# A change to a kernel

A Trainium2 kernel in raw Bass. Each change is traced through the code before it is run; then its result is given, and at the end why.

## The inputs

From the reference program:

~~~python
kernel_name = 'mk_gnn_ffn_d4_gnn_r16_923d71'
~~~

The reference program's inputs, by name, type and shape:

~~~text
x: float32 [625, 512]
src: int32 [10000]
dst: int32 [10000]
edge_attr_128: float32 [10000, 128]
node_vec1: float32 [625, 1]
L0_gnn_eps: float32 []
L0_gnn_W1: float32 [512, 1024]
L0_gnn_b1: float32 [1024]
L0_gnn_g1: float32 [1024]
L0_gnn_be1: float32 [1024]
L0_gnn_W2: float32 [1024, 512]
L0_gnn_b2: float32 [512]
L0_gnn_g2: float32 [512]
L0_gnn_be2: float32 [512]
L0_ffn_router_w: float32 [512, 8]
L0_ffn_w1: float32 [8, 512, 128]
L0_ffn_b1: float32 [8, 128]
L0_ffn_w2: float32 [8, 128, 512]
L0_ffn_b2: float32 [8, 512]
L0_ffn_gamma: float32 [8, 512]
L0_ffn_beta: float32 [8, 512]
L1_gnn_We: float32 [3, 128, 512]
L1_gnn_be: float32 [3, 512]
L1_gnn_eps: float32 [3]
L1_gnn_W1: float32 [3, 512, 512]
L1_gnn_b1: float32 [3, 512]
L1_gnn_W2: float32 [3, 512, 512]
L1_gnn_b2: float32 [3, 512]
L1_gnn_gamma: float32 [3, 512]
L1_gnn_beta: float32 [3, 512]
L1_gnn_Wf: float32 [512, 512]
L1_gnn_bf: float32 [512]
L1_ffn_w_gating: float32 [512, 6]
L1_ffn_gamma: float32 [512]
L1_ffn_w1: float32 [6, 512, 128]
L1_ffn_w2: float32 [6, 128, 512]
L2_gnn_f_w1: float32 [64, 16]
L2_gnn_f_b1: float32 [16]
L2_gnn_f_w2: float32 [16, 16]
L2_gnn_f_b2: float32 [16]
L2_gnn_s1_w: float32 [4, 16, 512]
L2_gnn_s1_b: float32 [4, 512]
L2_gnn_b1_w: float32 [4, 16, 512]
L2_gnn_b1_b: float32 [4, 512]
L2_gnn_wq: float32 [4, 512, 512]
L2_gnn_bq: float32 [4, 512]
L2_gnn_wk: float32 [4, 512, 512]
L2_gnn_bk: float32 [4, 512]
L2_gnn_wv: float32 [4, 512, 512]
L2_gnn_bv: float32 [4, 512]
L2_gnn_wo: float32 [4, 512, 512]
L2_gnn_bo: float32 [4, 512]
L2_gnn_s2_w: float32 [4, 16, 512]
L2_gnn_s2_b: float32 [4, 512]
L2_gnn_b2_w: float32 [4, 16, 512]
L2_gnn_b2_b: float32 [4, 512]
L2_gnn_m_w1: float32 [4, 512, 512]
L2_gnn_m_b1: float32 [4, 512]
L2_gnn_m_w2: float32 [4, 512, 512]
L2_gnn_m_b2: float32 [4, 512]
L2_ffn_router_w: float32 [64, 512]
L2_ffn_bias_corr: float32 [64]
L2_ffn_Wg: float32 [64, 512, 160]
L2_ffn_Wu: float32 [64, 512, 160]
L2_ffn_Wd: float32 [64, 160, 512]
L2_ffn_sWg: float32 [512, 512]
L2_ffn_sWu: float32 [512, 512]
L2_ffn_sWd: float32 [512, 512]
L3_gnn_W1: float32 [512, 512]
L3_gnn_b1: float32 [512]
L3_gnn_W2: float32 [512, 512]
L3_gnn_b2: float32 [512]
L3_ffn_gate_w: float32 [512, 8]
L3_ffn_gate_b: float32 [8]
L3_ffn_w1: float32 [8, 512, 1024]
L3_ffn_b1: float32 [8, 1024]
L3_ffn_w2: float32 [8, 1024, 512]
L3_ffn_b2: float32 [8, 512]
~~~

## The kernel

This version passes the check below. Parts that the changes do not touch are left out, as marked.

~~~python
import concourse.bass as bass
from concourse import mybir
from contextlib import ExitStack
F32 = mybir.dt.float32
BF16 = mybir.dt.bfloat16
I32 = mybir.dt.int32
U32 = mybir.dt.uint32
ALU = mybir.AluOpType
ACT = mybir.ActivationFunctionType
AX = mybir.AxisListType
N, E, D = 625, 10000, 512
R = 125
T = N // R
EC = E // R
HF = 313
NP = 2 * HF
KD = D // 128
NSLOT = 84
SLOT_UNROLL = 4
# ... lines 20 to 24 left out
    def mark(self, ins):
        ins.then_inc(self.sem, 1)
        self.n += 1
# ... lines 28 to 34 left out
        self.readers, self.sems, self.slots = readers, sems, slots
# ... lines 36 to 47 left out
def matmul_rows(nc, out, lhs, rhs, nk):
    for k in range(nk):
        last = nc.tensor.matmul(out, lhs(k), rhs(k), start=(k == 0), stop=(k == nk - 1))
    return last
def matmul_columns(nc, slot, m, lhs, rhs, nk):
    for k in range(nk):
        for a in range(2):
            last = nc.tensor.matmul(slot[0:m, a, 0:HF], lhs(k), rhs(k)[:, a * HF:(a + 1) * HF],
                                    start=(k == 0), stop=(k == nk - 1))
    return last
class Program:
# ... lines 59 to 63 left out
    def sems(self, *names):
        return [self.ctx.enter_context(self.nc.semaphore(n)) for n in names]
def layer_norm_dve(nc, dve, b, chain, s, src, dst, eps_col=0, pre=None):
# ... lines 67 to 72 left out
    nc.vector.tensor_copy(b.var[0:R, 0:T], b.mv[0:R, :, 1]).then_inc(s["stats_ready"], 1)
# ... lines 74 to 81 left out
def transposes_pe(nc, pe, b, s, src, ready, banks=(6, 7), identity=None):
    for t in range(T):
        if ready is not None:
            pe.wait_ge(ready, t + 1)
        if t >= 2:
            pe.wait_ge(s["xt_ready"], t - 1)
        for k in range(KD):
            last = nc.tensor.transpose(b.ps[:, banks[t % 2], k * R:(k + 1) * R],
                                       src[:, t, k * 128:(k + 1) * 128], b.ident[0:R, 0:R])
        last.then_inc(s["transposed"], 1)
def transposes_act(nc, act, b, s, dst, banks=(6, 7)):
    for t in range(T):
        act.wait_ge(s["transposed"], t + 1)
        nc.scalar.activation(dst[:, :, t * R:(t + 1) * R],
                             b.ps[:, banks[t % 2], 0:KD * R].rearrange("p (k n) -> p k n", k=KD),
                             ACT.Copy).then_inc(s["xt_ready"], 1)
def semaphores(p, tag, *names):
    ctx = ExitStack()
    by_name = {n: ctx.enter_context(p.nc.semaphore(f"{tag}_{n}")) for n in names}
    p.open.append((ctx, by_name))
    return by_name
# ... lines 103 to 112 left out
def wait_positive(engine, sem, value):
    if not (isinstance(value, int) and value <= 0):
        engine.wait_ge(sem, value)
# ... lines 116 to 148 left out
def count_block(nc, p, b, A):
    s = semaphores(p, "count", "src_hot", "dst_hot", "counted", "copied")
    ps = b.ps
    U = 4
    with nc.Block(no_gpsimd_drain=True) as block:
# ... lines 154 to 178 left out
        def _(pe):
            for n, (s0, ns) in enumerate(passes):
                def column(i, u, start, stop):
                    j = n * EC + i * U + u
                    pe.wait_ge(s["dst_hot"], j + 1)
                    for q in range(ns):
                        for a in range(2):
                            last = nc.tensor.matmul(ps[0:R, 2 * q + a, 0:HF], b.src_hot[0:R, u, q * R:(q + 1) * R],
# ... lines 187 to 197 left out
def slots_block(nc, p, b, A, table):
    s = semaphores(p, "slots", "chain", "tiles_hot", "summed", "payload", "initial", "initial_in", "reloaded")
    scattered, = p.sems("slots_scattered")
    NB = T
    with nc.Block() as block:
# ... lines 203 to 220 left out
        def _(pe):
            pe.wait_ge(s["tiles_hot"], 1)
            hot = b.tile_hot[0:R, :, :].rearrange("p k j -> p (k j)")
# ... lines 224 to 227 left out
        def _(dve):
# ... lines 229 to 231 left out
            ge, hot = b.tile_ge[0:R, :, :], b.tile_hot[0:R, :, :]
# ... lines 233 to 288 left out
def attributes_block(nc, p, b, A):
    s = semaphores(p, "attr", "slot_begun", "idx_copied", "transposed", "stored")
    arrived = p.sems("attr_in0", "attr_in1", "attr_in2", "attr_in3")
    U = SLOT_UNROLL
    turns = NSLOT // U
    with nc.Block() as block:
        @block.gpsimd
        def _(pool):
            def turn(i, first):
                for u in range(U):
                    t = i * U + u
                    if not first:
                        pool.wait_ge(arrived[u], 16 * i)
                    nc.gpsimd.tensor_copy(b.gather_idx[u][:, :], b.slot_edge[:, bass.ds(t, 1)])\
                        .then_inc(s["idx_copied"], 1)
                    pool.wait_ge(s["idx_copied"], t + 1)
                    pool.sem_inc(s["slot_begun"], 1)
                    if not first:
                        pool.wait_ge(s["transposed"], t - U + 1)
                        pool.sem_inc(s["slot_begun"], 1)
                    nc.gpsimd.indirect_dma_start(
                        b.gathered[u][:, 0:128], None, A["edge_attr_128"],
                        bass.IndirectOffsetOnAxis(ap=b.gather_idx[u][:, 0:1], axis=0)).then_inc(arrived[u], 16)
# ... lines 312 to 315 left out
        def _(pe):
            def turn(i):
                for u in range(U):
                    t = i * U + u
                    pe.wait_ge(arrived[u], 16 * (i + 1))
                    wait_positive(pe, s["stored"], t - 1)
                    nc.tensor.transpose(b.ps[:, u % 2, 0:128], b.gathered[u][:, 0:128], b.ident[:, :])\
                        .then_inc(s["transposed"], 1)
# ... lines 324 to 334 left out
def l0_gnn_block(nc, p, b, A):
    s = semaphores(p, "g0", "chain", "loaded", "stats_ready", "std_ready", "xn_ready", "eps_ready", "cnt_ready",
# ... lines 337 to 341 left out
    C = b.col_of
    with nc.Block(no_gpsimd_drain=True) as block:
        @block.sync
        def _(sp):
            sp.dma_start(b.eps_col[0:R, :], A["L0_gnn_eps"].partition_broadcast(R)).then_inc(s["eps_ready"], 16)
# ... lines 347 to 349 left out
        def _(pool):
            for t in range(T):
                pool.wait_ge(s["xn_ready"], t + 1)
# ... lines 353 to 355 left out
        def _(dve):
# ... lines 357 to 359 left out
            dve.wait_ge(s["eps_ready"], 16)
# ... lines 361 to 380 left out
            for t in range(T):
                dve.wait_ge(s["out_t"], t + 1)
                dve.wait_ge(s["sum_ready"], t + 1)
                v.tensor_tensor(b.X[0:R, t, :], b.H[0:R, t, :], b.ps[0:R, t % 4, :], ALU.add).then_inc(s["dve"], 1)
        @block.tensor
        def _(pe):
            for m in range(H2):
                if m == 0:
                    pe.wait_ge(s["xn_ready"], T)
                    pe.wait_ge(s["cnt_ready"], T)
                ring.acquire(pe, m)
                matmul_columns(nc, b.slot(ring.slot(m)), 128, lambda k: b.XN[0:R, k, m * 128:(m + 1) * 128],
                               lambda k: b.P[0:R, k, :], T).then_inc(s["mm"], 1)
            pe.wait_ge(s["loaded"], 32)
            for m in range(H1):
# ... lines 396 to 398 left out
                matmul_columns(nc, b.slot(ring.slot(H2 + m)), 128, lambda k: W1[:, k, m * 128:(m + 1) * 128],
                               lambda k: b.XT[:, k, :], KD).then_inc(s["mm"], 1)
            pe.wait_ge(s["bn_done"], H1)
            for m in range(H2):
                ring.acquire(pe, H2 + H1 + m)
                matmul_columns(nc, b.slot(ring.slot(H2 + H1 + m)), 128, lambda k: W2[:, k, m * 128:(m + 1) * 128],
                               lambda k: b.HT[:, k, :], H1).then_inc(s["mm"], 1)
            pe.wait_ge(s["bn_done"], H1 + H2)
            for t in range(T):
                if t >= 4:
                    pe.wait_ge(s["dve"], t - 3)
                for k in range(KD):
                    last = nc.tensor.transpose(b.ps[0:R, t % 4, k * 128:(k + 1) * 128],
                                               b.QT[:, k, t * R:(t + 1) * R], b.ident[:, :])
                last.then_inc(s["out_t"], 1)
        @block.scalar
        def _(act):
            layer_norm_act(nc, act, b, s, b.eps5[0:R, :])
            for m in range(H2):
                act.wait_ge(s["mm"], m + 1)
                nc.scalar.activation(halves(b.XT[:, m, :]), b.slot(ring.slot(m))[:, :, 0:HF], ACT.Copy)\
                    .then_inc(s["act"], 1)
            for m in range(H1 + H2):
                j = H2 + m
                act.wait_ge(s["mm"], j + 1)
                buf, mm, col = (b.HT, m, C["b1"] + m) if m < H1 else (b.QT, m - H1, C["b2"] + m - H1)
                if m == H1:
                    act.wait_ge(s["mm"], j + 1)
                nc.scalar.activation(halves(buf[:, mm, :]), b.slot(ring.slot(j))[:, :, 0:HF], ACT.Identity,
                                     bias=b.cols[:, col:col + 1]).then_inc(s["act"], 1)
                if m == H1 - 1 or m == H1 + H2 - 1:
# ... lines 430 to 435 left out
                    for q in range(nm):
                        nc.scalar.activation(buf[:, q, :], buf[:, q, :], ACT.Relu, scale=b.bn_scale[:, q:q + 1],
                                             bias=b.bn_bias[:, q:q + 1]).then_inc(s["bn_done"], 1)
def experts_top2(nc, dve, act_unused, c, b, logits, out, s, count):
# ... lines 440 to 449 left out
    for t in range(T):
        c.mark(v.tensor_scalar(b.gate_hot[0:R, t, 0:8], b.iota[0:R, 0:8], b.top_idxf[0:R, t, 0:1], None,
                               ALU.is_equal))
    c.wait()
    for t in range(T):
        c.mark(v.scalar_tensor_tensor(b.gate_hot[0:R, t, 0:8], b.iota[0:R, 0:8], b.top_idxf[0:R, t, 1:2],
                                      b.gate_hot[0:R, t, 0:8], ALU.is_equal, ALU.add))
# ... lines 457 to 467 left out
def l0_ffn_block(nc, p, b, A):
    s = semaphores(p, "f0", "chain", "loaded", "stats_ready", "std_ready", "xn_ready", "transposed", "xt_ready",
             "logits", "logits_copied", "logits_shifted", "gates_exp", "gates_ready", "gates_t", "gt_ready", "beta_mm", "beta_added",
             "hidden_mm", "hidden_ready", "y_mm", "y_read", "var_ready", "std_e", "affine", "normed", "scaled", "added")
# ... lines 472 to 476 left out
    S = [b.H[0:R, :, :], b.V[0:R, :, :], b.P[0:R, :, 0:D]]
    C = b.col_of["f0b1"]
    with nc.Block(no_gpsimd_drain=True) as block:
# ... lines 480 to 488 left out
        def _(dve):
            c = Chain(dve, s["chain"])
            v = nc.vector
            layer_norm_dve(nc, dve, b, c, s, b.X[0:R, :, :], b.XN[0:R, :, :])
# ... lines 493 to 502 left out
            def statistics(e):
                sb = S[e % 3]
                for t in range(T):
                    j = e * T + t
                    if e >= 3:
                        dve.wait_ge(s["added"], T * (e - 3) + t + 1)
                    dve.wait_ge(s["y_mm"], j + 1)
                    v.tensor_tensor(sb[:, t, :], b.XN[0:R, t, :], b.ps[0:R, 4 + j % 4, :], ALU.add)\
# ... lines 511 to 530 left out
            def accumulate(e):
                for t in range(T):
# ... lines 533 to 535 left out
                    if e:
                        dve.wait_ge(s["added"], T * (e - 1) + t + 1)
                    v.tensor_tensor(b.X[0:R, t, :], b.X[0:R, t, :], S[e % 3][:, t, :], ALU.add)\
                        .then_inc(s["added"], 1)
# ... lines 540 to 554 left out
        def _(pe):
            transposes_pe(nc, pe, b, s, b.XN[0:R, :, :], s["xn_ready"])
            pe.wait_ge(s["xt_ready"], T)
            pe.wait_ge(s["loaded"], 96)
            for t in range(T):
                last = matmul_rows(nc, b.ps[0:R, 5, t * 8:(t + 1) * 8], lambda k: b.XT[:, k, t * R:(t + 1) * R],
                                   lambda k: b.router[:, k * 8:(k + 1) * 8], KD)
            last.then_inc(s["logits"], 1)
            def hidden(e):
                if e >= 2:
                    pe.wait_ge(s["hidden_ready"], e - 1)
                matmul_columns(nc, b.slot(e % 2), 128, lambda k: W1[:, e, k, :], lambda k: b.XT[:, k, :], KD)\
# ... lines 567 to 570 left out
            for t in range(T):
                last = nc.tensor.transpose(b.ps[0:8, 6 + t // 4, (t % 4) * 128:(t % 4) * 128 + R],
                                           b.gates[0:R, t, 0:8], b.ident[0:R, 0:R])
            last.then_inc(s["gates_t"], 1)
# ... lines 575 to 591 left out
                        .then_inc(s["y_mm"], 1)
                if e + 2 < NE:
                    hidden(e + 2)
        @block.scalar
        def _(act):
            layer_norm_act(nc, act, b, s, b.eps5[0:R, :])
            transposes_act(nc, act, b, s, b.XT)
            for e in range(2):
                act.wait_ge(s["hidden_mm"], e + 1)
                nc.scalar.activation(halves(b.HT[:, e, :]), b.slot(e % 2)[:, :, 0:HF], ACT.Relu,
                                     bias=b.cols[:, C + e:C + e + 1]).then_inc(s["hidden_ready"], 1)
            experts_top2_act(nc, act, b, s)
            act.wait_ge(s["gates_t"], 1)
            gt = b.GT[0:8, 0:4 * R].rearrange("p (t n) -> p t n", t=4)
            nc.scalar.activation(gt, b.ps[0:8, 6, :].rearrange("p (t n) -> p t n", t=4)[:, :, 0:R], ACT.Copy)\
                .then_inc(s["gt_ready"], 1)
            nc.scalar.activation(b.GT[0:8, 4 * R:N], b.ps[0:8, 7, 0:R], ACT.Copy).then_inc(s["gt_ready"], 1)
            for e in range(NE):
                act.wait_ge(s["var_ready"], e + 1)
                if e:
                    act.wait_ge(s["affine"], e)
                nc.scalar.activation(b.std[0:R, 0:T], b.var[0:R, 0:T], ACT.Sqrt, bias=b.eps6[0:R, :])\
                    .then_inc(s["std_e"], 1)
                if e + 2 < NE:
                    act.wait_ge(s["hidden_mm"], e + 3)
                    nc.scalar.activation(halves(b.HT[:, e + 2, :]), b.slot(e % 2)[:, :, 0:HF], ACT.Relu,
                                         bias=b.cols[:, C + e + 2:C + e + 3]).then_inc(s["hidden_ready"], 1)
                act.wait_ge(s["affine"], e + 1)
                for t in range(T):
                    nc.scalar.activation(S[e % 3][:, t, :], S[e % 3][:, t, :], ACT.Identity,
                                         scale=b.aff[0:R, e % 2, 0, t:t + 1], bias=b.aff[0:R, e % 2, 1, t:t + 1])\
                        .then_inc(s["normed"], 1)
def l1_gnn_blocks(nc, p, b, A, hb):
    s0 = semaphores(p, "g1s", "chain", "stats_ready", "std_ready", "xn_ready")
    with nc.Block(no_gpsimd_drain=True) as block:
        @block.vector
        def _(dve):
            layer_norm_dve(nc, dve, b, Chain(dve, s0["chain"]), s0, b.X[0:R, :, :], b.H[0:R, :, :])
# ... lines 630 to 646 stand in the diff
            def _(sp):
                for x in sm.values():
                    sp.sem_clear(x)
                sp.dma_start(b.RB[:, 0:2048], A["L1_gnn_rows"][bass.ds(layer, 1), :].rearrange("a n -> (a n)")
                             .partition_broadcast(128)).then_inc(se["vectors"], 16)
# ... lines 652 to 720 stand in the diff
                c = Chain(dve, se["chain"])
                dve.wait_ge(se["vectors"], 32)
# ... lines 723 to 765 stand in the diff
            @block.sync
            def _(sp):
                for x in se.values():
# ... lines 769 to 775 stand in the diff
                    matmul_columns(nc, b.slot(ring.slot(m)), 128, lambda k: W1[:, k, m * 128:(m + 1) * 128],
                                   lambda k: b.XT[:, k, :], KD).then_inc(s["mm"], 1)
                ring.wait_read(pe, KD - 1)
                for t in range(T):
                    ring.acquire(pe, KD + t)
                    matmul_rows(nc, b.slot(ring.slot(KD + t))[0:R, 0, :], lambda k: b.HT[:, k, t * R:(t + 1) * R],
# ... lines 782 to 788 stand in the diff
                                         bias=b.lcols[:, m:m + 1]).then_inc(s["act"], 1)
                for t in range(T):
                    act.wait_ge(s["dve"], t + 1)
                    nc.scalar.activation(b.V[0:R, t, :], b.V[0:R, t, :], ACT.Relu).then_inc(s["g_ready"], 1)
                layer_norm_act(nc, act, b, s, b.eps5[0:R, :])
            @block.vector
# ... lines 795 to 800 stand in the diff
                    v.tensor_tensor(b.V[0:R, t, :], b.RB[0:R, 512:1024], b.slot(ring.slot(j))[0:R, 0, :], ALU.add)\
                        .then_inc(s["dve"], 1)
                dve.wait_ge(s["g_ready"], T)
                layer_norm_dve(nc, dve, b, c, s, b.V[0:R, :, :], b.H[0:R, :, :])
                dve.wait_ge(s["xn_ready"], T)
                for t in range(T):
                    c.mark(v.tensor_tensor(b.H[0:R, t, :], b.H[0:R, t, :], b.RB[0:R, 1024:1536], ALU.mult))
                c.wait()
                for t in range(T):
                    c.mark(v.tensor_tensor(b.H[0:R, t, :], b.H[0:R, t, :], b.RB[0:R, 1536:2048], ALU.add))
    s = semaphores(p, "g1f", "loaded", "transposed", "xt_ready", "mm", "sum", "dve")
    Wf = b.W[:, 0:2048].rearrange("p (k n) -> p k n", k=KD)
    with nc.Block(no_gpsimd_drain=True) as block:
        @block.sync
        def _(sp):
            sp.dma_start(b.W[:, 0:2048], A["L1_gnn_Wf"]).then_inc(s["loaded"], 16)
            sp.dma_start(b.RB[:, 0:512], A["L1_gnn_bf"].partition_broadcast(128)).then_inc(s["loaded"], 16)
        @block.tensor
        def _(pe):
            transposes_pe(nc, pe, b, s, b.H[0:R, :, :], None)
            pe.wait_ge(s["xt_ready"], T)
            pe.wait_ge(s["loaded"], 32)
            for t in range(T):
                matmul_rows(nc, b.ps[0:R, t, :], lambda k: b.XT[:, k, t * R:(t + 1) * R], lambda k: Wf[:, k, :], KD)\
                    .then_inc(s["mm"], 1)
        @block.scalar
        def _(act):
            transposes_act(nc, act, b, s, b.XT)
        @block.vector
        def _(dve):
            dve.wait_ge(s["loaded"], 32)
            for t in range(T):
                nc.vector.tensor_tensor(b.X[0:R, t, :], b.X[0:R, t, :], b.RB[0:R, 0:512], ALU.add)\
                    .then_inc(s["sum"], 1)
            dve.wait_ge(s["sum"], T)
            for t in range(T):
                dve.wait_ge(s["mm"], t + 1)
                nc.vector.tensor_tensor(b.X[0:R, t, :], b.X[0:R, t, :], b.ps[0:R, t, :], ALU.add).then_inc(s["dve"], 1)
def l1_ffn_blocks(nc, p, b, A):
    NE = 6
    s = semaphores(p, "f1", "chain", "loaded", "stats_ready", "std_ready", "xn_ready", "transposed", "xt_ready",
# ... lines 842 to 844 left out
    with nc.Block(no_gpsimd_drain=True) as block:
# ... lines 846 to 853 left out
        def _(dve):
            c = Chain(dve, s["chain"])
            v = nc.vector
            c.mark(v.memset(b.logits[0:R, :, 0:8], -HUGE))
            layer_norm_dve(nc, dve, b, c, s, b.X[0:R, :, :], b.XN[0:R, :, :])
# ... lines 859 to 870 left out
            for t in range(T):
                c.mark(v.tensor_scalar(b.gate_hot[0:R, t, 0:NE], b.iota[0:R, 0:NE], b.top_idxf[0:R, t, 0:1], None,
                                       ALU.is_equal))
# ... lines 874 to 893 left out
        def _(pe):
            transposes_pe(nc, pe, b, s, b.XN[0:R, :, :], s["xn_ready"])
            pe.wait_ge(s["xt_ready"], T)
            pe.wait_ge(s["loaded"], 64)
            for t in range(T):
                last = matmul_rows(nc, b.ps[0:R, 5, t * NE:(t + 1) * NE], lambda k: b.XT[:, k, t * R:(t + 1) * R],
                                   lambda k: b.router[:, k * NE:(k + 1) * NE], KD)
            last.then_inc(s["logits"], 1)
        @block.scalar
        def _(act):
            layer_norm_act(nc, act, b, s, b.eps5[0:R, :])
            transposes_act(nc, act, b, s, b.XT)
# ... lines 906 to 908 left out
    s = semaphores(p, "f1x", "chain", "stats_ready", "std_ready", "xn_ready", "scaled", "transposed", "xt_ready", "hidden_mm",
             "hidden_ready", "y_mm", "added")
    with nc.Block(no_gpsimd_drain=True) as block:
        @block.vector
        def _(dve):
            c = Chain(dve, s["chain"])
            v = nc.vector
            layer_norm_dve(nc, dve, b, c, s, b.XN[0:R, :, :], b.H[0:R, :, :])
            for t in range(T):
                dve.wait_ge(s["xn_ready"], t + 1)
                v.tensor_tensor(b.H[0:R, t, :], b.H[0:R, t, :], b.RB[0:R, 0:512], ALU.mult).then_inc(s["scaled"], 1)
            for j in range(NE * T):
                e, t = j // T, j % T
                dve.wait_ge(s["y_mm"], j + 1)
                if e:
                    dve.wait_ge(s["added"], j - T + 1)
                v.scalar_tensor_tensor(b.X[0:R, t, :], b.ps[0:R, 4 + j % 4, :], b.gates[0:R, t, e:e + 1],
                                       b.X[0:R, t, :], ALU.mult, ALU.add).then_inc(s["added"], 1)
        @block.tensor
        def _(pe):
            transposes_pe(nc, pe, b, s, b.H[0:R, :, :], s["scaled"])
            pe.wait_ge(s["xt_ready"], T)
            def hidden(e):
                if e >= 2:
                    pe.wait_ge(s["hidden_ready"], e - 1)
                matmul_columns(nc, b.slot(e % 2), 128, lambda k: W1[:, e, k, :], lambda k: b.XT[:, k, :], KD)\
                    .then_inc(s["hidden_mm"], 1)
            hidden(0)
            for e in range(NE):
# ... lines 938 to 940 left out
                for t in range(T):
                    j = e * T + t
                    if j >= 4:
                        pe.wait_ge(s["added"], j - 3)
# ... lines 945 to 947 left out
        def _(act):
            layer_norm_act(nc, act, b, s, b.eps5[0:R, :])
            transposes_act(nc, act, b, s, b.XT)
# ... lines 951 to 954 left out
def l2_start_block(nc, p, b, A):
    s = semaphores(p, "g2s", "chain", "stats_ready", "std_ready", "xn_ready", "loaded", "angles", "embedded", "h1_mm", "h1",
             "cond_mm", "cond", "cnt_max", "log_ready", "masked", "ones")
    NF = 64
    ph, q, r, emb = (b.XT[0:NF, i, :] for i in range(4))
    hid = b.QT[0:16, 0, :]
    C = b.col_of
# ... lines 962 to 964 left out
    with nc.Block(no_gpsimd_drain=True) as block:
        @block.sync
        def _(sp):
            sp.dma_start(b.XT[0:NF, 0, 0:N], A["node_vec1"].partition_broadcast(NF)).then_inc(s["loaded"], 16)
# ... lines 969 to 974 left out
        def _(dve):
            c = Chain(dve, s["chain"])
            v = nc.vector
            for t in range(T):
                c.mark(v.tensor_scalar(b.P[0:R, t, :], b.CNT[0:R, t, :], 1.0, None, ALU.max))
# ... lines 980 to 1007 left out
        def _(act):
            act.wait_ge(s["cnt_max"], 1)
            nc.scalar.activation(b.LOGC[0:R, :, :], b.P[0:R, :, :], ACT.Ln).then_inc(s["log_ready"], 1)
# ... lines 1011 to 1022 left out
def conditioned_norm_dve(nc, dve, b, c, s):
    v = nc.vector
    layer_norm_dve(nc, dve, b, c, s, b.H[0:R, :, :], b.XN[0:R, :, :])
    for t in range(T):
        z = b.XN[0:R, t, :]
        dve.wait_ge(s["xn_ready"], t + 1)
# ... lines 1029 to 1031 left out
def conditioned_norm_pe(nc, pe, b, s, affine):
    for t in range(T):
        if t >= 2:
            pe.wait_ge(s["y_ready"], t - 1)
        for a in range(2):
            last = nc.tensor.matmul(b.ps[0:R, 2 * (t % 2) + a, :], b.GT[0:17, t * R:(t + 1) * R],
                                    affine[:, a * D:(a + 1) * D], start=True, stop=True)
        last.then_inc(s["cond_mm"], 1)
    transposes_pe(nc, pe, b, s, b.XN[0:R, :, :], s["y_ready"])
    pe.wait_ge(s["xt_ready"], T)
def l2_gnn_blocks(nc, p, b, A):
    norm = ("chain", "loaded", "stats_ready", "std_ready", "xn_ready", "cond_mm", "y_ready", "transposed", "xt_ready")
    sq = semaphores(p, "g2q", *norm, "vectors", "mm", "act", "dve")
    sa = semaphores(p, "g2a", "chain", "score_mm", "score_read", "shift_ready", "exp_ready", "p_ready", "t_mm", "pt_ready", "ot_mm",
              "ot_ready", "out_mm", "out_read", "added", "pad_zero")
    sm = semaphores(p, "g2m", *norm, "mm", "act", "dve", "added")
    weights_o, weights_m = p.sems("g2_wo_loaded", "g2_wm_loaded")
# ... lines 1049 to 1052 left out
    P = [b.P[0:R, :, :], b.W[0:R, 12288:12288 + T * NP].rearrange("p (t n) -> p t n", t=T)]
    NH = 4
    scale = 128.0 ** -0.5
    with nc.Fori(0, 4) as layer:
# ... lines 1057 to 1060 left out
        with nc.Block(no_gpsimd_drain=True) as block:
            @block.sync
            def _(sp):
                for x in [*sm.values(), weights_m]:
                    sp.sem_clear(x)
                for i in range(2):
                    sp.dma_start(b.affine[i], part("L2_gnn_sb")[:, 1024 * i:1024 * (i + 1)]).then_inc(s["vectors"], 16)
# ... lines 1068 to 1074 left out
            def _(dve):
# ... lines 1076 to 1079 left out
                for m in range(NH):
                    dve.wait_ge(s["mm"], m + 1)
                    v.tensor_scalar(halves(b.QT[:, m, :]), b.slot(ring.slot(m))[:, :, 0:HF], b.lcols[:, m:m + 1],
                                    scale, ALU.add, ALU.mult).then_inc(s["dve"], 1)
                for t in range(T):
                    j = 2 * NH + t
                    dve.wait_ge(s["mm"], j + 1)
# ... lines 1087 to 1089 left out
            def _(pe):
                pe.wait_ge(s["vectors"], 32)
                conditioned_norm_pe(nc, pe, b, s, b.affine[0])
                pe.wait_ge(s["loaded"], 48)
                for j in range(2 * NH):
                    ring.acquire(pe, j)
                    m = j % NH
                    matmul_columns(nc, b.slot(ring.slot(j)), 128,
                                   lambda k: Wqkv[j // NH][:, k, m * 128:(m + 1) * 128],
                                   lambda k: b.XT[:, k, :], KD).then_inc(s["mm"], 1)
                for t in range(T):
                    j = 2 * NH + t
                    ring.acquire(pe, j)
                    matmul_rows(nc, b.slot(ring.slot(j))[0:R, 0, :], lambda k: b.XT[:, k, t * R:(t + 1) * R],
                                lambda k: Wqkv[2][:, k, :], KD).then_inc(s["mm"], 1)
            @block.scalar
            def _(act):
# ... lines 1107 to 1109 left out
                for m in range(NH):
                    j = NH + m
                    act.wait_ge(s["mm"], j + 1)
# ... lines 1113 to 1115 left out
        with nc.Block(no_gpsimd_drain=True) as block:
# ... lines 1117 to 1124 left out
            def _(pe):
                def score(h, t):
# ... lines 1127 to 1129 left out
                    matmul_columns(nc, b.slot(j % 2), R, lambda k: b.QT[:, h, t * R:(t + 1) * R],
                                   lambda k: b.KT[:, h, :], 1).then_inc(s["score_mm"], 1)
                for t in range(T):
                    score(0, t)
                for h in range(NH):
                    for t in range(T):
# ... lines 1136 to 1141 left out
                        for d in range(T):
                            last = nc.tensor.transpose(b.ps[0:R, 4 + d // 4, (d % 4) * 128:(d % 4) * 128 + R],
                                                       P[h % 2][:, t, d * R:(d + 1) * R], b.ident[0:R, 0:R])
                        last.then_inc(s["t_mm"], 1)
# ... lines 1146 to 1159 left out
            def _(dve):
# ... lines 1161 to 1183 left out
                for t in range(T):
# ... lines 1185 to 1188 left out
                    v.tensor_tensor(b.H[0:R, t, :], b.H[0:R, t, :], b.XN[0:R, t, :], ALU.add).then_inc(s["added"], 1)
            @block.scalar
            def _(act):
# ... lines 1192 to 1198 left out
                for h in range(NH):
                    for t in range(T):
# ... lines 1201 to 1205 left out
                        nc.scalar.activation(b.PT[0:R, 0:4, t * R:(t + 1) * R],
                                             b.ps[0:R, 4, :].rearrange("p (d n) -> p d n", d=4)[:, :, 0:R],
                                             ACT.Copy).then_inc(s["pt_ready"], 1)
# ... lines 1209 to 1215 left out
        with nc.Block(no_gpsimd_drain=True) as block:
# ... lines 1217 to 1221 left out
            def _(dve):
# ... lines 1223 to 1225 left out
                for t in range(T):
                    j = KD + t
                    dve.wait_ge(s["mm"], j + 1)
# ... lines 1229 to 1231 left out
                    v.tensor_tensor(b.H[0:R, t, :], b.H[0:R, t, :], b.V[0:R, t, :], ALU.add).then_inc(s["added"], 1)
            @block.tensor
            def _(pe):
                conditioned_norm_pe(nc, pe, b, s, b.affine[1])
                pe.wait_ge(weights_m, 16)
                for m in range(KD):
                    ring2.acquire(pe, m)
                    matmul_columns(nc, b.slot(ring2.slot(m)), 128, lambda k: M1[:, k, m * 128:(m + 1) * 128],
                                   lambda k: b.XT[:, k, :], KD).then_inc(s["mm"], 1)
# ... lines 1241 to 1260 left out
def l2_ffn_block(nc, p, b, A):
# ... lines 1262 to 1267 left out
    biased, masked, hot = b.V[0:R, :, 64:128], b.V[0:R, :, 128:192], b.V[0:R, :, 192:256]
    combine = b.combine[0:R, :, :]
    with nc.Block(no_gpsimd_drain=True) as block:
# ... lines 1271 to 1276 left out
        def _(pe):
# ... lines 1278 to 1280 left out
            for t in range(T):
                last = matmul_rows(nc, b.ps[0:R, 6, t * NE:(t + 1) * NE], lambda k: b.XT[:, k, t * R:(t + 1) * R],
# ... lines 1283 to 1366 left out
                v.tensor_tensor(b.X[0:R, t, :], b.X[0:R, t, :], b.ps[0:R, t, :], ALU.add).then_inc(s["added"], 1)
# ... lines 1368 to 1370 left out
def route_block(nc, p, b, tag, r, hot, gates):
    NE, K, NS = r.ne, r.k, r.ns
    s = semaphores(p, tag, "chain", "summed", "payload", "numbered", "initial", "initial_in", "stored", "ends", "ends_t",
                   "compared", "expert_mm", "reloaded")
    scattered, = p.sems(f"{tag}_scattered")
    lf = b.LOGC[:, :, :].rearrange("p t n -> p (t n)")
    pf = b.P[:, :, :].rearrange("p t n -> p (t n)")
# ... lines 1378 to 1385 left out
    before = scratch(0, (T + 1) * NE).rearrange("p (t e) -> p t e", t=T + 1)
# ... lines 1387 to 1389 left out
    slots, ends_a, ends_b, first = (scratch(1344 + 64 * i, NE) for i in range(4))
# ... lines 1391 to 1481 left out
def route_pool(nc, pool, b, s, r, U, arrived, scattered, transposed, scaled):
    NS = r.ns
# ... lines 1484 to 1487 left out
        nc.gpsimd.tensor_copy(b.gather_idx[u][:, :], b.slot_node[:, bass.ds(sl, 1)]).then_inc(s["idx_copied"], 1)
# ... lines 1489 to 1519 left out
def gather_back_block(nc, p, b, tag, r):
    s = semaphores(p, tag, "in0", "in1", "added")
    arrived = [s["in0"], s["in1"]]
# ... lines 1523 to 1540 left out
def l2_routed_blocks(nc, p, b, A, r):
    HE, HC = 160, 80
    NS, U = r.ns, 4
    turns = NS // U
# ... lines 1545 to 1547 left out
    arrived = p.sems(*(f"f2_rows_in{u}" for u in range(U)))
# ... lines 1549 to 1557 left out
    with nc.Block() as block:
# ... lines 1559 to 1582 left out
        def _(pe):
            def rows_transposed(i, u):
# ... lines 1585 to 1588 left out
                for k in range(KD):
                    last = nc.tensor.transpose(b.ps[:, u % 2, k * 128:(k + 1) * 128],
                                               b.gathered[u][:, k * 128:(k + 1) * 128], b.ident[:, :])
                last.then_inc(s["x_mm"], 1)
            def step(sl, i, u):
# ... lines 1594 to 1601 left out
                if inside(sl - 1):
                    pe.wait_ge(s["h_ready"], sl)
                    wait_positive(pe, s["ht_ready"], sl - 2)
                    for q in range(2):
                        last = nc.tensor.transpose(b.ps[0:HC, 4 + (u - 1) % 2, q * 128:(q + 1) * 128],
# ... lines 1607 to 1666 left out
def l3_gnn_block(nc, p, b, A):
# ... lines 1668 to 1671 left out
    with nc.Block(no_gpsimd_drain=True) as block:
# ... lines 1673 to 1677 left out
        def _(pe):
            for t in range(T):
                for k in range(T):
                    last = nc.tensor.matmul(b.ps[0:R, 5, t:t + 1], b.CNT[0:R, k, t * R:(t + 1) * R],
# ... lines 1682 to 1725 left out
def l3_ffn_block(nc, p, b, A):
# ... lines 1727 to 1729 left out
    with nc.Block(no_gpsimd_drain=True) as block:
# ... lines 1731 to 1736 left out
        def _(pe):
# ... lines 1738 to 1740 left out
            for t in range(T):
                last = matmul_rows(nc, b.ps[0:R, 5, t * NE:(t + 1) * NE], lambda k: b.XT[:, k, t * R:(t + 1) * R],
# ... lines 1743 to 1745 left out
            for t in range(T):
                last = nc.tensor.transpose(b.ps[0:8, 6 + t // 4, (t % 4) * 128:(t % 4) * 128 + R],
# ... lines 1748 to 1776 left out
def l3_routed_blocks(nc, p, b, A, r):
    NS, U, H2 = r.ns, 2, 2 * D // 128
    turns = NS // U
# ... lines 1780 to 1782 left out
    arrived = p.sems("f3_rows_in0", "f3_rows_in1")
# ... lines 1784 to 1790 left out
    with nc.Block() as block:
# ... lines 1792 to 1818 left out
        def _(pe):
            def rows_transposed(i, u):
# ... lines 1821 to 1824 left out
                for k in range(KD):
                    last = nc.tensor.transpose(b.ps[:, 0, k * 128:(k + 1) * 128],
# ... lines 1827 to 1883 left out
def build(nc, A, out, table, hb, route2, route3):
    ctx = ExitStack()
    with ctx:
# ... lines 1887 to 1889 left out
        b.ps = ctx.enter_context(nc.psum_tensor("ps", [128, 8, 512], F32))
        b.slot = lambda j: b.ps[:, 2 * j:2 * j + 2, :]
        b.X = sb("X", [128, T, D])
        b.XN = sb("XN", [128, T, D])
        b.H = sb("H", [128, T, D])
        b.V = sb("V", [128, T, D])
        b.XT = sb("XT", [128, KD, NP])
        b.HT = sb("HT", [128, 8, NP])
        b.QT = sb("QT", [128, KD, NP])
        b.KT = sb("KT", [128, KD, NP])
        b.CNT = sb("CNT", [128, T, NP])
        b.LOGC = sb("LOGC", [128, T, NP])
        b.P = sb("P", [128, T, NP])
        b.W = sb("W", [128, 16384])
        b.RB = sb("RB", [128, 2048])
        b.ident, b.tri = sb("ident", [128, 128]), sb("tri", [128, 128])
        b.ones = sb("ones", [128, 128])
        b.iota = sb("iota", [128, NP])
# ... lines 1908 to 1911 left out
        b.col_of, at = {}, 0
# ... lines 1913 to 1917 left out
        b.eps_col = sb("eps_col", [128, 1])
# ... lines 1919 to 1935 left out
        b.gather_idx = [sb(f"gather_idx{u}", [128, 1], I32) for u in range(SLOT_UNROLL)]
        qt, kt = (x[:, :, :].rearrange("p k n -> p (k n)") for x in (b.QT, b.KT))
        b.gathered = [qt[:, 512 * u:512 * (u + 1)] for u in range(SLOT_UNROLL)]
        b.message = [kt[:, 512 * u:512 * (u + 1)] for u in range(SLOT_UNROLL)]
        pf, lf = (x[:, :, :].rearrange("p t n -> p (t n)") for x in (b.P, b.LOGC))
        b.hot = [pf[:, 128 * u:128 * u + R] for u in range(SLOT_UNROLL)]
        b.attr = [pf[:, 512 + 128 * u:640 + 128 * u] for u in range(SLOT_UNROLL)]
        b.eid, b.place = lf[:, 128:128 + EC], lf[:, 256:256 + EC].bitcast(I32)
        b.slot_src, b.slot_edge, b.slot_off = (lf[:, 512 + 128 * i:512 + 128 * i + NSLOT].bitcast(I32) for i in range(3))
        b.slot_dst = lf[:, 896:896 + NSLOT]
# ... lines 1946 to 1950 left out
        b.EAT = b.W[:, 0:NSLOT * 128]
# ... lines 1952 to 1954 left out
        at = [0]
# ... lines 1956 to 1960 left out
        at[0] = 0
# ... lines 1962 to 2052 left out
def kernel(**inputs):
# ... lines 2054 to 2062 left out
    hb = nc.dram_tensor("node_rows", (N, D), F32).ap()
# ... lines 2064 to 2073 left out
~~~

## The check

Each version is built for the chip and then run in the instruction-level simulator with its race detector on. The run must end, and the outputs must be finite and agree with the reference within bounds. A version can fail by a data race, a semaphore race, a deadlock, NaN or inf, wrong values, a read of memory that it has not written, or a refusal by the build. The simulator fills memory that was never written with NaN and refuses most reads of bytes that still belong to an earlier tile.

## Change 1, to the kernel above

~~~diff
--- before.py
+++ after.py
@@ -630,17 +630,25 @@
         @block.scalar
         def _(act):
             layer_norm_act(nc, act, b, s0, b.eps5[0:R, :])
-    se = semaphores(p, "g1e", "chain", "slot_begun", "vectors", "weights", "hb_ready", "hb_stored", "idx_copied", "agg_ready", "attr_copied", "edge_mm", "pre_ready", "relu_ready", "hot_ready", "sum_mm", "added")
-    sm = semaphores(p, "g1m", "chain", "transposed", "xt_ready", "mm", "act", "dve", "relu", "g_ready",
-              "stats_ready", "std_ready", "xn_ready")
-    arrived = p.sems("g1_in0", "g1_in1", "g1_in2", "g1_in3")
-    U, turns = SLOT_UNROLL, NSLOT // SLOT_UNROLL
+    GR, HR, PR = 12, 8, 3
+    se = semaphores(p, "g1e", "chain", "vectors", "we_in", "weights", "hb_ready", "hb_stored", "eps_ready", "edge_mm",
+                    "pre_ready", "relu_ready", "hot_ready", "sum_mm", *(f"rows_in{u}" for u in range(GR)))
+    arrived = [se[f"rows_in{u}"] for u in range(GR)]
+    sm = semaphores(p, "g1m", "chain", "agg_act", "agg_dve", "transposed", "xt_ready", "mm", "act", "dve", "relu",
+                    "g_ready", "stats_ready", "std_ready", "xn_ready")
     w0 = NSLOT * 128
     We = b.W[:, w0:w0 + 512]
     W1 = b.W[:, w0 + 512:w0 + 2560].rearrange("p (k n) -> p k n", k=KD)
     W2 = b.W[:, w0 + 2560:w0 + 4608].rearrange("p (k n) -> p k n", k=KD)
     AGG = b.XN
-    agg_flat = b.XN[:, :, :].rearrange("p t d -> p (t d)")
+    sums = b.ps[0:R, 3:8, :].rearrange("p t d -> p (t d)")
+    edges = [x[:, :, :].rearrange("p k n -> p (k n)")[:, 512 * u:512 * (u + 1)] for x in (b.QT, b.KT, b.XT)
+             for u in range(4)]
+    pf = b.P[:, :, :].rearrange("p t n -> p (t n)")
+    hot = [pf[:, 128 * u:128 * u + R] for u in range(HR)]
+    eps_eye = pf[0:R, 1024:1024 + R]
+    zeros_f32 = pf[0:1, 1152:1408]
+    zeros = zeros_f32.bitcast(BF16)
     with nc.Fori(0, 3) as layer:
         with nc.Block() as block:
             @block.sync
@@ -652,69 +660,54 @@
                 sp.dma_start(b.eps_col[:, :], A["L1_gnn_eps"][bass.ds(layer, 1)].partition_broadcast(128))\
                     .then_inc(se["vectors"], 16)
                 sp.dma_start(b.W[:, w0:w0 + 512], A["L1_gnn_We"][bass.ds(layer, 1), :, :]
-                             .rearrange("a p n -> p (a n)")).then_inc(se["weights"], 16)
+                             .rearrange("a p n -> p (a n)")).then_inc(se["we_in"], 16)
+                for t in range(T):
+                    sp.wait_ge(se["hb_ready"], t + 1)
+                    sp.dma_start(hb[t * R:(t + 1) * R, :], b.V[0:R, t, :]).then_inc(se["hb_stored"], 16)
                 sp.dma_start(b.W[:, w0 + 512:w0 + 4608], A["L1_gnn_W12"][bass.ds(layer, 1), :, :]
                              .rearrange("a p n -> p (a n)")).then_inc(se["weights"], 16)
                 sp.dma_start(b.lcols[:, 0:4], A["L1_gnn_b1"][bass.ds(layer, 1), :, :]
                              .rearrange("a p n -> p (a n)")).then_inc(se["weights"], 16)
-                for t in range(T):
-                    sp.wait_ge(se["hb_ready"], t + 1)
-                    sp.dma_start(hb[t * R:(t + 1) * R, :], b.V[0:R, t, :]).then_inc(se["hb_stored"], 16)
-                sp.wait_ge(se["weights"], 48)
+                sp.wait_ge(se["weights"], 32)
             @block.gpsimd
             def _(pool):
                 pool.wait_ge(se["hb_stored"], 16 * T)
-                def turn(i, first):
-                    for u in range(U):
-                        t = i * U + u
-                        if not first:
-                            pool.wait_ge(arrived[u], 16 * (layer * turns + i))
-                        nc.gpsimd.tensor_copy(b.gather_idx[u][:, :], b.slot_src[:, bass.ds(t, 1)])\
-                            .then_inc(se["idx_copied"], 1)
-                        pool.wait_ge(se["idx_copied"], t + 1)
-                        if not first:
-                            pool.wait_ge(se["pre_ready"], t - U + 1)
-                        pool.sem_inc(se["slot_begun"], 1)
-                        nc.gpsimd.indirect_dma_start(
-                            b.gathered[u][:, :], None, hb,
-                            bass.IndirectOffsetOnAxis(ap=b.gather_idx[u][:, 0:1], axis=0)).then_inc(arrived[u], 16)
-                turn(0, True)
-                with pool.Fori(1, turns) as i:
-                    turn(i, False)
+                for t in range(NSLOT):
+                    if t >= GR:
+                        pool.wait_ge(se["sum_mm"], t - GR + 1)
+                    nc.gpsimd.indirect_dma_start(
+                        edges[t % GR], None, hb,
+                        bass.IndirectOffsetOnAxis(ap=b.slot_src[:, t:t + 1], axis=0)).then_inc(arrived[t % GR], 16)
             @block.tensor
             def _(pe):
-                pe.wait_ge(se["weights"], 48)
-                def edge_product(t, u):
-                    pe.wait_ge(se["attr_copied"], t + 1)
-                    wait_positive(pe, se["pre_ready"], t - 1)
-                    nc.tensor.matmul(b.ps[:, u % 2, :], b.attr[u % U][:, :], We, start=True, stop=True)\
+                def edge_product(t):
+                    if t >= PR:
+                        pe.wait_ge(se["pre_ready"], t - PR + 1)
+                    nc.tensor.matmul(b.ps[:, t % PR, :], b.EAT[:, t * 128:(t + 1) * 128], We, start=True, stop=True)\
                         .then_inc(se["edge_mm"], 1)
-                def turn(i, last):
-                    for u in range(U):
-                        t = i * U + u
-                        if not (last and u == U - 1):
-                            edge_product(t + 1, u + 1)
-                        pe.wait_ge(se["hot_ready"], t + 1)
-                        pe.wait_ge(se["relu_ready"], t + 1)
-                        wait_positive(pe, se["added"], t - 1)
-                        nc.tensor.matmul(b.ps[0:R, 2 + u % 2, :], b.hot[u][:, :], b.message[u][:, :],
-                                         start=True, stop=True).then_inc(se["sum_mm"], 1)
-                edge_product(0, 0)
-                turn(0, False)
-                with pe.Fori(1, turns - 1) as i:
-                    turn(i, False)
-                turn(turns - 1, True)
+                pe.wait_ge(se["we_in"], 16)
+                for t in range(PR - 1):
+                    edge_product(t)
+                pe.wait_ge(se["eps_ready"], 1)
+                for k in range(T):
+                    nc.tensor.matmul(sums[:, k * D:(k + 1) * D], eps_eye, b.H[0:R, k, :], start=True, stop=False,
+                                     skip_group_check=True)
+                for t in range(NSLOT):
+                    off = pe.value_load(b.slot_off[0:1, t:t + 1], min_val=0, max_val=(T - 1) * D)
+                    if t + PR - 1 < NSLOT:
+                        edge_product(t + PR - 1)
+                    pe.wait_ge(se["hot_ready"], t + 1)
+                    pe.wait_ge(se["relu_ready"], t + 1)
+                    nc.tensor.matmul(sums[:, bass.ds(off, D)], hot[t % HR], edges[t % GR], start=False, stop=False,
+                                     skip_group_check=True).then_inc(se["sum_mm"], 1)
+                for k in range(T):
+                    nc.tensor.matmul(sums[:, k * D:(k + 1) * D], zeros[:, 0:R], zeros[:, 0:D], start=False, stop=True,
+                                     skip_group_check=True)
             @block.scalar
             def _(act):
-                def turn(i):
-                    for u in range(U):
-                        t = i * U + u
-                        act.wait_ge(se["pre_ready"], t + 1)
-                        nc.scalar.activation(b.message[u][:, :], b.message[u][:, :], ACT.Relu)\
-                            .then_inc(se["relu_ready"], 1)
-                turn(0)
-                with act.Fori(1, turns) as i:
-                    turn(i)
+                for t in range(NSLOT):
+                    act.wait_ge(se["pre_ready"], t + 1)
+                    nc.scalar.activation(edges[t % GR], edges[t % GR], ACT.Relu).then_inc(se["relu_ready"], 1)
             @block.vector
             def _(dve):
                 v = nc.vector
@@ -723,43 +716,19 @@
                 for t in range(T):
                     v.tensor_tensor(b.V[0:R, t, :], b.H[0:R, t, :], b.RB[0:R, 0:512], ALU.add)\
                         .then_inc(se["hb_ready"], 1)
+                c.mark(v.memset(zeros_f32, 0.0))
                 c.link(v.tensor_scalar(b.eps_col[:, :], b.eps_col[:, :], 1.0, None, ALU.add))
-                for t in range(T):
-                    v.tensor_scalar(AGG[0:R, t, :], b.H[0:R, t, :], b.eps_col[0:R, 0:1], None, ALU.mult)\
-                        .then_inc(se["agg_ready"], 1)
-                def copy_attributes(t, u):
-                    wait_positive(dve, se["edge_mm"], t - U + 1)
-                    v.tensor_scalar(b.attr[u % U][:, :], b.EAT[:, bass.ds(t * 128, 128)], 1.0, None, ALU.mult)\
-                        .then_inc(se["attr_copied"], 1)
-                def add_sum(t, u):
-                    off = dve.value_load(b.slot_off[0:1, bass.ds(t, 1)], min_val=0, max_val=(T - 1) * D)
-                    dve.wait_ge(se["sum_mm"], t + 1)
-                    wait_positive(dve, se["added"], t)
-                    v.tensor_tensor(agg_flat[0:R, bass.ds(off, D)], agg_flat[0:R, bass.ds(off, D)],
-                                    b.ps[0:R, 2 + u % 2, :], ALU.add).then_inc(se["added"], 1)
-                def turn(i, first, last):
-                    for u in range(U):
-                        t = i * U + u
-                        if not (last and u >= U - 2):
-                            copy_attributes(t + 2, u + 2)
-                        if not first:
-                            dve.wait_ge(se["sum_mm"], t - U + 1)
-                        dve.wait_ge(arrived[u], 16 * (layer * turns + i + 1))
-                        dve.wait_ge(se["edge_mm"], t + 1)
-                        v.tensor_tensor(b.message[u][:, :], b.gathered[u][:, :], b.ps[:, u % 2, :], ALU.add)\
-                            .then_inc(se["pre_ready"], 1)
-                        v.tensor_scalar(b.hot[u][:, :], b.iota[:, 0:R], b.slot_dst[:, bass.ds(t, 1)], None,
-                                        ALU.is_equal).then_inc(se["hot_ready"], 1)
-                        if not (first and u == 0):
-                            add_sum(t - 1, u + 1)
-                dve.wait_ge(se["agg_ready"], T)
-                copy_attributes(0, 0)
-                copy_attributes(1, 1)
-                turn(0, True, False)
-                with dve.Fori(1, turns - 1) as i:
-                    turn(i, False, False)
-                turn(turns - 1, False, True)
-                add_sum(NSLOT - 1, U - 1)
+                v.tensor_scalar(eps_eye, b.ident[0:R, 0:R], b.eps_col[0:R, 0:1], None, ALU.mult)\
+                    .then_inc(se["eps_ready"], 1)
+                for t in range(NSLOT):
+                    if t >= HR:
+                        dve.wait_ge(se["sum_mm"], t - HR + 1)
+                    v.tensor_scalar(hot[t % HR], b.iota[:, 0:R], b.slot_dst[:, t:t + 1], None, ALU.is_equal)\
+                        .then_inc(se["hot_ready"], 1)
+                    dve.wait_ge(se["edge_mm"], t + 1)
+                    dve.wait_ge(arrived[t % GR], 16 * (t // GR + 1))
+                    v.tensor_tensor(edges[t % GR], edges[t % GR], b.ps[:, t % PR, :], ALU.add)\
+                        .then_inc(se["pre_ready"], 1)
         s = sm
         ring = Ring(["act"] * 4 + ["dve"] * 5, {"act": s["act"], "dve": s["dve"]}, 3)
         with nc.Block(no_gpsimd_drain=True) as block:
@@ -769,7 +738,14 @@
                     sp.sem_clear(x)
             @block.tensor
             def _(pe):
-                transposes_pe(nc, pe, b, s, AGG[0:R, :, :], None)
+                for t in range(T):
+                    pe.wait_ge(s["agg_dve" if t % 2 else "agg_act"], t // 2 + 1)
+                    if t >= 2:
+                        pe.wait_ge(s["xt_ready"], t - 1)
+                    for k in range(KD):
+                        last = nc.tensor.transpose(b.ps[:, t % 2, k * R:(k + 1) * R],
+                                                   AGG[0:R, t, k * 128:(k + 1) * 128], b.ident[0:R, 0:R])
+                    last.then_inc(s["transposed"], 1)
                 pe.wait_ge(s["xt_ready"], T)
                 for m in range(KD):
                     ring.acquire(pe, m)
@@ -782,7 +758,10 @@
                                 lambda k: W2[:, k, :], KD).then_inc(s["mm"], 1)
             @block.scalar
             def _(act):
-                transposes_act(nc, act, b, s, b.XT)
+                for t in range(0, T, 2):
+                    nc.scalar.activation(AGG[0:R, t, :], sums[:, t * D:(t + 1) * D], ACT.Copy)\
+                        .then_inc(s["agg_act"], 1)
+                transposes_act(nc, act, b, s, b.XT, banks=(0, 1))
                 for m in range(KD):
                     act.wait_ge(s["mm"], m + 1)
                     nc.scalar.activation(halves(b.HT[:, m, :]), b.slot(ring.slot(m))[:, :, 0:HF], ACT.Relu,
@@ -795,6 +774,8 @@
             def _(dve):
                 v = nc.vector
                 c = Chain(dve, s["chain"])
+                for t in range(1, T, 2):
+                    v.tensor_copy(AGG[0:R, t, :], sums[:, t * D:(t + 1) * D]).then_inc(s["agg_dve"], 1)
                 for t in range(T):
                     j = KD + t
                     dve.wait_ge(s["mm"], j + 1)
~~~

### Trace

1. Inventory by hunk.
   - Hunk 1: `se` loses five names and gains `we_in`, `eps_ready` and twelve `rows_in`. `sm` gains `agg_act` and `agg_dve`. New views are `sums` (banks 3-7), `edges` (QT, KT, XT), `hot`, `eps_eye` and `zeros` (all in P).
   - Hunk 2: the sync engine reorders its DMAs. The pool unrolls 84 gathers with offsets straight from `slot_src`. The PE accumulates in PSUM with a dynamic bank. ACT applies relu in place.
   - Hunk 3: the DVE writes `zeros`, `eps_eye` and `hot`, and adds in place into `edges`.
   - Hunks 4-6: the second block copies `sums` to AGG on ACT and DVE, and the transposes move to banks 0 and 1.

2. Do the new views overlap? P holds 5*626 = 3130 floats per partition. `hot` covers 0..1020, `eps_eye` 1024..1148, `zeros_f32` 1152..1407. Each of QT, KT and XT has 4*626 = 2504 floats, and four 512-wide pieces end at 2048. The slot tables lie in LOGC. EAT is W 0..10751, and the layer weights are 10752..15359 of 16384. Nothing overlaps.

3. Sync order. `vectors` reaches 32 and the DVE waits 32. `we_in` reaches 16 and the PE waits 16. `weights` now gets two increments, and `sp.wait_ge(se["weights"], 32)` matches. `hb_stored` reaches 80 and the pool waits `16 * T` = 80. The `hb_ready` waits now stand before the W12 load, but the DVE needs only `vectors`, already issued. No cycle forms here.

4. Do the twelve arrival semaphores survive three layers? They are now in `se`, and the second block's sync clears every `se.values()`. The wait `16 * (t // GR + 1)` restarts at 16 each layer and ends at 112 for t = 72..83. The old form multiplied by `layer`; the new one relies on the clear. All 84 arrivals are waited by the DVE before the first block ends, so none is in flight at the clear. A semaphore's next gather (t+12) waits for `sum_mm` t+1, which follows the wait for arrival t. Only one DMA per semaphore is in flight, as the Trainium skill's DMA page asks.

5. Gather ring by hand. Gathers t = 0..11 go at once into `edges[0..11]`. Gather 12 waits `sum_mm` 1, so matmul 0 has read `edges[0]`. Gather 83 waits 72, so matmul 71 is done with `edges[11]`. The DVE add and ACT relu on the slot precede that matmul through `pre_ready` and `relu_ready`. The offsets come from static columns of `slot_src`, which this block never writes, so dropping the `gather_idx` copy and its waits leaves nothing unordered.

6. PSUM ring for edge products. Products 0 and 1 go to banks 0 and 1. At t = 0, product 2 takes bank 2 without a wait. At t = 1, product 3 waits `pre_ready` 1, so add 0 has read bank 0. At t = 40, product 42 (bank 0) waits 40, so add 39 (bank 0) is done. At t = 81, product 83 (bank 2) waits 81, covering add 80. The DVE never reads a bank the PE is writing.

7. Could this deadlock? DVE at t waits `sum_mm` t-7, then `edge_mm` t+1, then arrival t. Product t is issued in PE turn t-2, before that turn's sum, and needs only add t-3. The PE sum of t needs hot t, add t and relu t. Gather t needs sum t-12. Every dependence points backward, so the chain progresses; at t = 0 product 0 precedes everything.

8. `hot` reuse: write 8 waits `sum_mm` 1, and write 83 (slot 3) waits 76, so matmul 75 (slot 3) is done. Across layers the block boundary separates them.

9. Accumulation flags. `eps_eye` x H with `start=True` opens each of banks 3..7 over all 512 columns and 125 partitions. The products' `start=True` in banks 0-2 clears only their own banks: the PSUM page says the zero region is one 2 KiB bank. Later sums use `start=False`, so they add. The offset is the one previously used in `agg_flat`, a multiple of 512 up to 2048 for add-by-tile, so each write fills one bank. eps_eye is (1+eps) on the diagonal and symmetric, giving (1+eps)H, what the old AGG seed held.

10. Is `zeros` written before the closing matmuls? `c.mark(v.memset(zeros_f32, 0.0))` precedes `c.link`. The body of `link` is left out; used before a dependent read of `eps_col`, it must wait the chain, whose count includes the memset. `eps_eye` then increments `eps_ready`, which the PE waits. 256 floats bitcast give 512 bf16, so `[1,125]` by `[1,512]` is a legal K=1 matmul that adds zero.

11. The closing matmuls carry no semaphore, and the next block's ACT reads `sums` immediately. Is that ordered? It rests on the end-of-block drain. The printed code leans on it for DVE writes too: the final `c.mark` writes to H have no wait, and the next block's PE transposes H with `ready` None. The PE case needs the same drain of its engine; the block's code is not shown, but it is a block-wide barrier.

12. Second block. ACT copies t = 0, 2, 4 (banks 3, 5, 7) and the DVE t = 1, 3 (banks 4, 6), while the PE writes banks 0 and 1. No bank is shared. PE waits are agg_act 1, agg_dve 1, agg_act 2, agg_dve 2, agg_act 3; the totals are 3 and 2. `transposes_act(..., banks=(0, 1))` matches. ACT issues its copies before waiting for `transposed`, so no cycle.

13. Ring slots 0-2 use banks 0-5. The first matmul into slot 0 follows `xt_ready` T. Slots 1 and 2 include banks 3, 4 and 5, whose reads were waited through both agg semaphores. `sm` is cleared in the first block, including the new names.

14. XT's pad column 625: `matmul_columns` reads it. Flat positions 625, 1251 and 1877 now hold relu'd edge values, finite, and position 2503 is untouched. In this block the outcome lands only in column 625 of HT, which the 125-wide row slices never read.

15. Builder questions. The PE now makes 84 unrolled `pe.value_load` calls, where the DVE had twelve call sites. Whether registers are recycled is not visible. A PSUM output at a register offset is also new here; the Trainium skill speaks of register-held PSUM offsets as reaching the chip, and float32 output meets the 4-byte rule. Twelve SWDGE gathers may be outstanding; the Trainium skill gives no count at which that overflows.

16. Weighing. No unordered access, stale semaphore or value change was found. The riskiest new access is the register-offset accumulation into `sums[:, bass.ds(off, D)]`; it is closed by the `start=True` seeding of all five banks, with the block end ordering the reads. The residual risk is a build refusal over registers. The forecast is a pass.

Verdict before the run: it passes the check (chance of passing: 77 in 100).

### Result

The version failed with a semaphore race.

~~~text
SemaphoreRace: Pool (I-5358) drains, which waits for semaphore $182 g1e_rows_in0 to reach 224, the software DGE's count for the DMAs it queued on it, but the semaphore is at 112 after being decremented or cleared without a dma_reset: on hardware Pool is still waiting (dma_reset the semaphore before clearing it).
~~~

## Trying a fix

The message has Pool's drain waiting for `g1e_rows_in0` to reach 224, the software DGE's count, with the semaphore at 112. Each of the twelve semaphores serves 84 / 12 = 7 gathers, so one layer adds 7 * 16 = 112. The change puts them in `se` through `*(f"rows_in{u}" for u in range(GR))`, and the second block clears every `se.values()`. The queue's count is not reset with it: after the second layer it stands at 224 against 112. Step 4 counted arrivals and missed this second counter. A repair must keep both counts cumulative. Allocating through `p.sems`, as the old `arrived` did, removes them from the clear; the DVE wait must then add seven increments of 16 per completed layer. No printed line shows the form of a `dma_reset`.

~~~diff
--- before.py
+++ after.py
@@ -633,6 +633,6 @@
     GR, HR, PR = 12, 8, 3
     se = semaphores(p, "g1e", "chain", "vectors", "we_in", "weights", "hb_ready", "hb_stored", "eps_ready", "edge_mm",
-                    "pre_ready", "relu_ready", "hot_ready", "sum_mm", *(f"rows_in{u}" for u in range(GR)))
-    arrived = [se[f"rows_in{u}"] for u in range(GR)]
+                    "pre_ready", "relu_ready", "hot_ready", "sum_mm")
+    arrived = p.sems(*(f"g1_in{u}" for u in range(GR)))
     sm = semaphores(p, "g1m", "chain", "agg_act", "agg_dve", "transposed", "xt_ready", "mm", "act", "dve", "relu",
                     "g_ready", "stats_ready", "std_ready", "xn_ready")
@@ -727,5 +727,5 @@
                         .then_inc(se["hot_ready"], 1)
                     dve.wait_ge(se["edge_mm"], t + 1)
-                    dve.wait_ge(arrived[t % GR], 16 * (t // GR + 1))
+                    dve.wait_ge(arrived[t % GR], 16 * (layer * (NSLOT // GR) + t // GR + 1))
                     v.tensor_tensor(edges[t % GR], edges[t % GR], b.ps[:, t % PR, :], ALU.add)\
                         .then_inc(se["pre_ready"], 1)
~~~

The semaphores stand at 112, 224 and 336 after the three layers, matching the queue's cumulative count. The DVE's waits run from 16 to 112, 128 to 224 and 240 to 336. New risks are 84 unrolled waits with a layer-dependent value, which may strain registers, and twelve semaphores held for the program instead of four. The old kernel used the same kind of wait and the reported run already entered the second layer, so a pass is likely. Chance of passing: 86 in 100.

The patched version passed the check.

The run confirms that keeping the twelve arrival semaphores out of the clear, with waits cumulative over the layers, cures the fault in the simulator; the patched version was not run on a chip. Nothing of the redesign is given up except the per-layer clear of these semaphores. "A repair must keep both counts cumulative" is too strong: the message also allows "dma_reset the semaphore before clearing it".

## Why change 1 failed

The rule that decides the case comes from the message: the software DGE keeps its own count of what it queued on a semaphore, a Pool drain waits for that count, and a clear without a dma_reset leaves it alone. The drain is likely that of `with nc.Block() as block:`, the one block in the loop printed without `no_gpsimd_drain=True`.

Before the change, `arrived = p.sems("g1_in0", "g1_in1", "g1_in2", "g1_in3")` kept the semaphores out of the cleared group. With the change, by the message, Pool on a chip would still be waiting, a hang.

The trace in hindsight. Step 4 went wrong. It noticed that the old form multiplied by `layer` and that the new one relies on the clear, then closed on the fact that no gather is in flight at the clear. That shows only that the DVE's waits see the right values. It assumed that the semaphore has no other waiter and no counter beside it. The old waits, `16 * (layer * turns + i + 1)`, were the printed hint: they stood on semaphores outside `se`, while the `se` names were cleared.

Step 11 mentions the end-of-block drain for PE and DVE but does not ask what Pool's drain waits for. Steps 15 and 16 put the remaining risk on registers and a dynamic PSUM offset; the patched version keeps both and passes. The ring and bank arithmetic of steps 5, 6 and 8 holds on a recount.

To carry over. When a change moves the completion semaphore of Pool-issued (software DGE) DMAs into a group that is cleared before a Pool drain that waits for DMAs queued on it, as here for the next layer's gathers, check for a dma_reset before the clear, or keep the semaphore uncleared with cumulative waits; having no DMA in flight at the clear is not enough, because that drain waits for the DGE's own running count.
